# A change to a kernel

A Trainium2 kernel in raw Bass. Each change is traced through the code before it is run; then its result is given, and at the end why.

## The inputs

From the reference program:

~~~python
kernel_name = 'mk_macaron_d1_jaxref_r8_aa1f4d'
~~~

The reference program's inputs, by name, type and shape:

~~~text
L0_attn_x: float32 [4, 512, 256]
L0_attn_W_in: float32 [256, 256]
L0_attn_W_out: float32 [256, 256]
L0_attn_log_A: float32 [32, 8]
L0_attn_W_dt: float32 [32, 256]
L0_attn_b_dt: float32 [32]
L0_ffn_gate_w: float32 [16, 256]
L0_ffn_gate_b: float32 [16]
L0_ffn_w1_shared: float32 [256, 176]
L0_ffn_w2_shared: float32 [176, 256]
L0_ffn_w3_shared: float32 [256, 176]
L0_ffn_w1_routed: float32 [16, 256, 176]
L0_ffn_w2_routed: float32 [16, 176, 256]
L0_ffn_w3_routed: float32 [16, 256, 176]
~~~

## The kernel

This version passes the check below. Parts that the changes do not touch are left out, as marked.

~~~python
import concourse.bass as bass
from concourse import mybir
from contextlib import ExitStack
import numpy as np
B, T, D = 4, 512, 256
H = 176
NE, TOPK = 16, 4
HEADS = 32
P = 128
N = B * T
NT = N // P
DC = D // P
HC = H // 2
HB = H - P
HD = P + 64
NSLOT_MAX = (N * TOPK + NE * (P - 1)) // P
UN = 4
NS = NSLOT_MAX
NT_TE = -(-NS // UN) * UN
STEPS = NT + NS
LAG_X, LAG_H, LAG_E, LAG_T, LAG_Y = 0, 2, 1, 4, 6
PE_UN = 2 * UN
NHD, NHA = 4, 2
PHASE_HIGHS = {9: (4, 0), 11: (4, 1), 13: (5, 0), 14: (5, 1)}
DVE_UP = (0, 1)
POOL_UP = tuple(e for e in range(NE) if e not in DVE_UP)
LAG_HID = 5
NG = NT // 4
# ... lines 29 to 45 stand in the diff
CHAIN_HIGHS = {1: (6, 7, 8, 9), 5: (10,), 8: (11,)}
PICK_HIGHS = {0: 12, 2: 13, 4: 14, 6: 15}
LATE_AFTER = (6, 8, 10, 12)
ROUTED = ((0, NT - 3), (NT - 3, NT))
LAST_SILU = NT - 4
X_GROUPS = ((0, 4), (4, 8), (8, NT))
EPS = 1e-5
ROUND = float(2 ** 23 * P)
W13 = DC * 2 * H
W2C = 2 * D
WE = W13 + W2C
GS = 2 * H + NE
WSH = DC * GS + W2C
MT = 2
CHUNKS = [(t, t + MT) for t in range(0, NT - MT, MT)] + [(t, t + 1) for t in range(NT - MT, NT)]
NMC = len(CHUNKS)
POOL_CHUNKS = 3
NEXT = [(0, NT - MT), (NT - MT, NT)]
M_LAG = 4
MAMBA_E = 12
# ... lines 66 to 73 left out
def build(nc, x_d, w13r_d, w2r_d, w13s_d, w2s_d, wm_d, cst_d, hcst_d, out_d):
# ... lines 75 to 81 left out
    with ctx:
        def sb(name, shape, dt=f32):
            return ctx.enter_context(nc.sbuf_tensor(name, shape, dt))
        def sem(name):
            return ctx.enter_context(nc.semaphore(name))
        xn_dram = nc.dram_tensor("xn_scratch", (N, D), f32, kind="Internal").ap()
        sh_dram = nc.dram_tensor("shared_scratch", (N, D), f32, kind="Internal").ap()
        hid_dram = nc.dram_tensor("shared_hidden", (N, H), f32, kind="Internal").ap()
        ys_dram = nc.dram_tensor("ys_scratch", (NS * P, D), f32, kind="Internal").ap()
        w_base = -(-nc.sbuf_base // 32) * 32
        w_routed = sb("w_routed", [P, NE, 2, WE], f32r)
        w_shared = sb("w_shared", [P, 2, WSH], f32r)
        raw_routed = [nc.alloc_sbuf_tensor_at(f"raw_routed{g}", [P, 2, 2, WE], f32, offset=w_base + g * 4 * WE * 4)
                      for g in range(NE // 2)]
        raw_shared = nc.alloc_sbuf_tensor_at("raw_shared", [P, 2, WSH], f32, offset=w_base + NE * 2 * WE * 4)
        mroom = nc.alloc_sbuf_tensor_at("mamba_room", [P, (NE - MAMBA_E) * 2 * WE], f32, offset=w_base + MAMBA_E * 2 * WE * 4)
        stage = [sb("stage0", [P, WSH]), sb("stage1", [P, WE])]
        xres = sb("xres", [P, NT, D])
        r_base = -(-nc.sbuf_base // 32) * 32
        ring_r = sb("ring_r", [P, 2048], f32r)
        raw_ring = nc.alloc_sbuf_tensor_at("raw_ring", [P, 2048], f32, offset=r_base)
        ring_f = sb("ring_f", [P, 2048])
# ... lines 104 to 110 stand in the diff
        ring_h = ring_f[:, :].bitcast(f16)
        oh = ring_h[:, 2048:3072].rearrange("p (t k e) -> p t k e", t=NT, k=TOPK)
        prod = ring_f[:, 0:1024].rearrange("p (t k e) -> p t k e", t=NT, k=TOPK)
        pickA = [ring_h[:, b * 512:(b + 1) * 512].rearrange("p (k s) -> p k s", k=TOPK) for b in range(3)]
        picks = ([ring_h[:, 1536 + b * TOPK * NS:1536 + (b + 1) * TOPK * NS] for b in range(4)]
                 + [stage[0][:, 336 + b * TOPK * NS // 2:336 + (b + 1) * TOPK * NS // 2].bitcast(f16) for b in range(2)])
        pickA4, pickB4 = ([p.rearrange("p k s -> p (k s)").rearrange("p (s k) -> p s k", k=TOPK) for p in pickA],
                          [picks[b].rearrange("p (s k) -> p s k", k=TOPK) for b in (0, 2, 4)])
        pickB, pickS = ([picks[b].rearrange("p (k s) -> p k s", k=TOPK) for b in (h, h + 2, 4 + h)] for h in range(2))
        cst = sb("cst", [P, NCST])
        hcst = sb("hcst", [P, NHCST], f16)
        ident = cst[:, C_ID:C_ID + P]
        w2_shared = raw_shared[0:HC, 1, DC * GS:WSH]
# ... lines 124 to 127 left out
        lg = sb("lg", [P, NT, NE])
# ... lines 129 to 133 left out
        rstd = sb("rstd", [P, NT])
        nmr = sb("nmr", [P, NT])
        rt = [stage[0], stage[1]]
        si = sb("si", [P, NT * TOPK], i32)
        wk = sb("wk", [P, NT * TOPK])
        tokidx = sb("tokidx", [P, NS], i32)
        nega = sb("nega", [P, DC])
        hid_room = sb("hid_room", [P, 4 * H])
        hid += [hid_room[:, b * 2 * P:(b + 1) * 2 * P] for b in range(2)]
        r0 = lambda a, b: rt[0][:, a:b]
        r1 = lambda a, b: rt[1][:, a:b]
# ... lines 145 to 149 left out
        rawlg = r1(0, 256)
        by_expert = lambda a: a.rearrange("p (e t) -> p e t", e=NE)
        in_order = lambda a: a.rearrange("p (e t) -> p t e", e=NE)
        by_block = lambda a: a.rearrange("p (t e) -> p t e", e=NE)
        segments, rank = r1(0, 256), r1(0, 256)
        step_up, taken = ring_f[:, 0:256], ring_f[:, 0:256]
        whole_pad = ring_f[:, 0:NE * (NT + 1)].rearrange("p (e t) -> p e t", e=NE)
        counted, nth, waiting = ring_f[:, 272:528], ring_f[:, 272:528], ring_f[:, 0:256]
        current = ring_f[:, 528:528 + NE * NT + 1]
        teq = r1(1128, 1128 + NT_TE).bitcast(f16).rearrange("p (h s) -> p h s", h=2)
        m_w = [stage[0][:, 0:512], stage[0][:, 512:1024], stage[1][:, 0:512]]
        m_xT = [mroom[:, b * 512:(b + 1) * 512] for b in range(2)]
        m_xp = mroom[:, 1024:1536]
        m_xn = [mroom[:, 1536 + b * 512:2048 + b * 512].rearrange("p (t d) -> p t d", t=MT) for b in range(2)]
        m_y = [mroom[:, 2560 + b * 512:3072 + b * 512] for b in range(2)]
        early_rows = [r1(0, D), r1(D, 2 * D), r1(864, 864 + D), lg_room[:, 0:D],
                      raw_shared[:, 0, DC * GS:DC * GS + D], raw_shared[:, 0, DC * GS + D:WSH]]
        cg = [mroom[:, 3584 + b * TOPK * D:3584 + (b + 1) * TOPK * D].rearrange("p (k d) -> p k d", k=TOPK) for b in range(ROOMS)]
        shared_rows = [r0(b * D, (b + 1) * D) for b in range(4)]
        early_stats = r1(1120, 1168).rearrange("p (t s) -> p t s", s=6)
        early_mv = r1(1168, 1184).rearrange("p (t s) -> p t s", s=2)
        early_veps, early_tmp = r1(1184, 1192), r1(1192, 1200)
        cgl = [mroom[:, b * TOPK * D:(b + 1) * TOPK * D].rearrange("p (k d) -> p k d", k=TOPK) for b in range(NT - EARLY_TILES)]
        hidb = [r0(b * H, (b + 1) * H) for b in range(HID_AHEAD)]
        hidb += [mroom[:, 8 * TOPK * D + b * H:8 * TOPK * D + (b + 1) * H] for b in range(8)]
        xT4 = [[ring_r[:, (b * 2 + h) * 256:(b * 2 + h + 1) * 256] for h in range(2)] for b in range(4)]
        late = [w_routed[:, g, 0, :].bitcast(f32) for g in range(MAMBA_E, NE)]
        xn = [[late[(t // 4 + 2 * f) % 4][:, t % 4 * D:(t % 4 + 1) * D] for t in range(NT)] for f in range(2)]
        hidk = ([r1(256, 256 + H)] + [r1(512 + b * H, 512 + (b + 1) * H) for b in range(3)]
                + [r0(336 + b * H, 336 + (b + 1) * H) for b in range(4)]
                + [raw_shared[:, 0, DC * GS + b * H:DC * GS + (b + 1) * H] for b in range(2)]
                + [hid_room[:, b * H:(b + 1) * H] for b in range(4)]
                + [ring_f[:, 1536 + b * H:1536 + (b + 1) * H] for b in range(2)])
        m_t = [ring_f[:, b * 512:(b + 1) * 512] for b in range(2)]
        m_r = [ring_f[:, 1024 + b * 512:1024 + (b + 1) * 512] for b in range(2)]
        pb = [ctx.enter_context(nc.psum_tensor(f"bank{i}", [P, 512], f32)) for i in range(8)]
        p_hS, p_yS = [pb[0], pb[3]], [pb[1], pb[2], pb[4], pb[5]]
        p_hE, p_yE = [pb[4], pb[5], pb[7], pb[2]], [pb[6], pb[3]]
        q_xT, q_xp, q_z, q_y = [pb[3], pb[0]], [pb[4], pb[5], pb[2]], [pb[6], pb[1]], pb[7]
# ... lines 189 to 200 left out
        p_pre, p_tot, p_tok, p_te = (pb[0][:, 0:NT * NE], pb[0][:, NT * NE:2 * NT * NE], pb[1][:, 0:NS],
# ... lines 202 to 215 left out
        s_st = sem("shared_hidden_turned")
        s_hs = sem("shared_hidden_copied")
        s_sy = sem("shared_sums")
        s_sa = sem("shared_added")
        s_we = [sem(f"experts_loaded{i}") for i in range(MAMBA_E // 2)]
        s_wf = [sem(f"late_expert_loaded{i}") for i in range(NE - MAMBA_E)]
        s_wm = sem("mamba_loaded")
        s_shi = sem("shared_high")
        s_slo = sem("shared_low")
        s_whi = sem("weights_high")
        s_whd = sem("weights_high_by_dve")
        s_wla = sem("weights_low_up")
        s_wlo = sem("weights_low_down")
        s_ln = sem("variances_ready")
        s_sd = sem("deviation_ready")
# ... lines 231 to 237 stand in the diff
        s_h = sem("hidden_sums")
        s_lg = sem("logits_copied")
        s_a = sem("hidden_first")
        s_m = sem("hidden_product")
        s_s = sem("hidden_silu")
        s_ht = sem("hidden_transposed")
        s_hhi = sem("hT_high")
        s_hlo = sem("hT_low")
        s_y = sem("y_sums")
        s_yo = sem("y_out")
        s_yw = [sem(f"y_written{b}") for b in range(2)]
        s_sig = sem("sigmoid_ready")
        s_mem = sem("members_ready")
        s_cum = sem("counts_ready")
        s_pk = sem("picks_ready")
        s_pkb = sem("pick_tiles_ready")
        s_pka = sem("pick_slots_ready")
        s_pkd = sem("picks_used")
        s_te = sem("tile_ends_ready")
        s_ted = sem("tile_experts_summed")
        s_rt = sem("tile_experts_ready")
        s_ti = sem("token_indices_ready")
        s_cg = [sem(f"late_rows_gathered{b}") for b in range(ROOMS)]
        s_ct = [[sem(f"last_rows_gathered{b}_{q}") for q in range(TOPK)] for b in range(LATE - ROOMS)]
        s_sf = sem("shared_added_first")
        s_cd = sem("combined")
        s_er = [sem(f"early_row_fetched{r}") for r in range(ROWS)]
        s_ea = sem("early_added")
        s_wo = sem("mamba_out_loaded")
        s_dv = sem("dve_chain")
        s_fin = sem("layer_done")
        s_out = sem("out_written")
        m_s = {n: sem("m_" + n) for n in ("var2", "ln2", "r02", "scale2", "var", "ln", "r0", "scale", "xn", "xt", "xin", "xp", "xps", "z",
                                          "abs", "relu", "exp", "log", "sp", "a", "scan", "y", "res", "neg")}
        def tiles_of(k, ring):
            return -(-(NS - k) // ring)
        def highs(f, e):
            return e - NHD + 1 if f == 0 else NE - NHD + e - MAMBA_E + 1
        def combined_before(f, t):
            return TOPK * (f * LATE + max(0, t - EARLY_TILES))
        def combined_to(f, t):
            pair = t // 2
            if tile_by_tile(f, pair):
                return combined_before(f, t + 1)
            return combined_before(f, 2 * pair) + 2 * (TOPK - 1) + t % 2 + 1
        def gathered(f, t, q):
            i = t - EARLY_TILES
            return (s_cg[i], 16 * TOPK * (f + 1)) if i < ROOMS else (s_ct[i - ROOMS][q], 16 * (f + 1))
        def scaled(c):
            return 1 if c < 2 else 2 if c < 4 else c - 1
        def tiles_before(t):
            return min(NS, 4 * (t + 1) + NE - 1)
# ... lines 290 to 296 stand in the diff
            return f * -(-(EARLY - n % ROWS) // ROWS) + n // ROWS + 1
        def turned(n):
            return p_hE[2 + n % 2 if n < 4 else n % 4]
        def steps_in_picks(t):
            first = SH_ENDS + t * (SH_LAST - SH_ENDS) // NT
            return range(first, SH_ENDS + (t + 1) * (SH_LAST - SH_ENDS) // NT)
        def group(f):
            return 16 * 4 * (f + 1)
        def tile_by_tile(f, pair):
            return f == 1 or pair == NT // 2 - 1
        def tiles(c):
            return range(*CHUNKS[c])
        def part(c, q, u=None):
            w = P * len(tiles(c))
# ... lines 311 to 326 left out
        def pipeline(eng, count, stages, un=UN, looped=None):
            last = max(lag for lag, _ in stages)
# ... lines 329 to 339 left out
        def _(sp):
# ... lines 341 to 357 left out
            def xn_out(f, t):
                sp.wait_ge(s_xn, f * NT + t + 1)
                sp.dma_start(xn_dram[t * P:(t + 1) * P, :], xn[f][t]).then_inc(s_xw[t // 4], 16)
            def y_out(f, i, c):
                j = i * UN + c
                sp.wait_ge(s_yo, f * NS + j + 1)
                sp.dma_start(ys_dram[ds(j * P, P), :], yb[c % 2]).then_inc(s_yw[c % 2], 16)
            def hid_out(f, t):
                sp.wait_ge(s_m, f * STEPS + t + 1)
# ... lines 367 to 374 left out
            def hid_in(t):
                if t >= len(hidb):
                    sp.wait_ge(s_st, (t - len(hidb)) // 2 + 1)
# ... lines 378 to 380 left out
            for f in range(2):
# ... lines 382 to 395 left out
                for k in range(UN if f else 0):
# ... lines 397 to 415 left out
                with sp.Fori(1 if f else SHARED_BEHIND[-1] // UN, NS // UN) as i:
                    for k in range(UN):
                        y_out(f, i, k)
                for j in range(NS // UN * UN, NS):
                    y_out(f, 0, j)
                if f == 0:
                    sp.wait_ge(s_ea, EARLY)
# ... lines 423 to 426 left out
            for t in range(NT):
                sp.wait_ge(s_sa, t // 2 + 1)
                if t >= EARLY_TILES:
                    sp.wait_ge(s_cd, combined_to(1, t))
# ... lines 431 to 433 left out
        def _(pool):
            def low(e, rows, cols):
                return pool.tensor_tensor(w_routed[0:rows, e, 1, cols], raw_routed[e // 2][0:rows, e % 2, 1, cols],
                                          w_routed[0:rows, e, 0, cols].bitcast(f32), ALU.subtract)
# ... lines 438 to 443 left out
                if e in POOL_UP:
                    low(e, P, slice(0, W13)).then_inc(s_wlo, 1)
            def norm(f, t):
                for n, (first, _) in enumerate(X_GROUPS):
                    if f == 0 and t == first:
                        pool.wait_ge(s_nm, n + 1)
                if f == 1:
                    pool.wait_ge(m_s["scale2"], 1 if t < NEXT[0][1] else 2)
                    if t == 0:
                        pool.wait_ge(s_cd, combined_to(0, NT - 1))
                    if t == NT // 2:
                        pool.wait_ge(m_s["res"], NMC)
# ... lines 456 to 466 stand in the diff
                    for b in range(2):
# ... lines 468 to 475 stand in the diff
            def combine(f, t):
                for b in range(2):
                    pool.wait_ge(s_yw[b], written(f, b, tiles_before(t)))
                k = t - EARLY_TILES
                if f == 0:
                    if k >= ROOMS:
# ... lines 482 to 493 stand in the diff
                                            ).then_inc(gathered(f, t, q)[0], 16)
            def normalise(c):
                pool.wait_ge(m_s["scale"], scaled(c))
                pool.wait_ge(m_s["xt"], c - 1)
                for q, t in enumerate(tiles(c)):
                    last = pool.tensor_scalar(m_xn[c % 2][:, q, :], xres[:, t, :], rstd[:, t:t + 1], nmr[:, t:t + 1],
                                              ALU.mult, ALU.add)
                last.then_inc(m_s["xn"], 1)
            for f in range(2):
                for t in range(NT):
                    norm(f, t)
                for e in range(0 if f == 0 else MAMBA_E, NE):
                    low_expert(f, e)
                pool.wait_ge(s_ti, f + 1)
                for g in range(NG):
                    pool.wait_ge(s_xw[g], group(f))
                for j in range(NS):
                    gather(f, j)
                    for n in range(EARLY):
                        if early_after(n) == j:
                            fetch_early(f, n)
# ... lines 515 to 519 stand in the diff
                    combine(f, t)
                for c in range(NMC - POOL_CHUNKS if f == 0 else NMC, NMC):
                    normalise(c)
        @block.scalar
        def _(act):
            def table(n):
                act.add_instruction(mybir.InstLoadActFuncSet(
                    name=nc.get_next_instruction_name(), act_func_set_id=n, engine=mybir.EngineType.Activation))
            def high_up(f, e):
                if e < MAMBA_E:
                    act.wait_ge(s_we[e // 2], 32)
                else:
                    act.wait_ge(s_wf[e - MAMBA_E], 32 * (f + 1))
                    g = (e - MAMBA_E + 2 * f) % NG
                    act.wait_ge(s_xw[g], group(f))
                    act.wait_ge(s_xt, f * STEPS + 4 * g + 4)
# ... lines 536 to 545 left out
            def act_x(base):
                def stage(i, c):
                    n, b = base + i * UN + c, c % 2
                    act.wait_ge(s_xt, n + 1)
                    act.activation(xT[c % 4][0], p_xT[b][:, 0:DC * P], ACT.Copy).then_inc(s_xhi, 1)
                return stage
            def act_ht(f):
                def stage(i, c):
                    n, b = f * NS + i * UN + c, c % 2
                    act.wait_ge(s_ht, n + 1)
                    if f == 1 or not (isinstance(i, int) and c < 2):
                        act.wait_ge(s_y, n - 1)
                    act.activation(hT[b][0], p_hT[b][:, 0:2 * P], ACT.Copy).then_inc(s_hhi, 1)
                return stage
            def act_first(f, base):
                def stage(i, c):
                    n, b = i * UN + c, c % 2
# ... lines 563 to 565 left out
            def act_slot_out(f):
                def stage(i, c):
                    b = c % 2
                    act.wait_ge(s_y, f * NS + i * UN + c + 1)
                    if not (isinstance(i, int) and i * UN + c < 2):
                        act.wait_ge(s_yw[b], 16 * (f * tiles_of(b, 2) + i * (UN // 2) + c // 2))
                    act.activation(yb[b], p_y[b][:, 0:D], ACT.Copy).then_inc(s_yo, 1)
                return stage
            def early_root(g):
                tt = slice(*SCALED[g])
                act.wait_ge(m_s["var"], g + 1)
                act.activation(rstd[:, tt], early_veps[:, tt], ACT.Ln).then_inc(m_s["ln"], 1)
                act.wait_ge(m_s["ln"], g + 1)
                act.activation(rstd[:, tt], rstd[:, tt], ACT.Exp, scale=-0.5).then_inc(m_s["r0"], 1)
            def act_roots(f):
                def stage(i, c):
                    if f == 0 and isinstance(i, int) and c == TABLE_AFTER:
                        table(SET_LN_EXP)
                        early_root(0)
                return stage
            def act_silu(base):
                def stage(i, c):
                    act.wait_ge(s_m, base + i * UN + c + 1)
                    act.activation(hid[c % 4][:, 0:HD + HB], hid[c % 4][:, 0:HD + HB], ACT.Silu).then_inc(s_s, 1)
                return stage
            def xs_high(f, t):
                act.wait_ge(s_xt, f * STEPS + t + 1)
                if t >= 4:
                    act.wait_ge(s_h, f * STEPS + t - 3)
                act.activation(xT4[t % 4][0], p_xA[t % 4][:, 0:DC * P], ACT.Copy).then_inc(s_xhi, 1)
            def silu(f, t):
                act.wait_ge(s_h, f * STEPS + t + 1)
                act.activation(hidk[t], p_hA[t % 4][:, 0:H], ACT.Silu).then_inc(s_a, 1)
            def logits(f, t):
                act.wait_ge(s_h, f * STEPS + t + 1)
# ... lines 601 to 605 left out
            def copy_early(n):
# ... lines 607 to 609 left out
                act.activation(hTe[n % 3], turned(n)[0:HC, 0:2 * P], ACT.Copy).then_inc(s_eh, 1)
# ... lines 611 to 620 left out
            def copy_hidden(pair):
                act.wait_ge(s_st, pair + 1)
                if pair >= 4:
                    act.wait_ge(s_sy, pair - 3)
# ... lines 625 to 633 left out
            for f in range(2):
                base = f * STEPS
# ... lines 636 to 685 left out
                    for g in range(NG):
                        act.wait_ge(s_hw[g], group(0))
                else:
                    for b in range(4):
                        act.wait_ge(s_sw[b], 16 * (NT // 4))
                pipeline(act, NS, [(LAG_H + 1, act_first(f, base)), (LAG_T + 1, act_ht(f)), (LAG_X, act_x(base)),
                                   (LAG_H + 1, act_silu(base)), (LAG_Y + 1, act_slot_out(f)), (LAG_Y + 1, act_roots(f))],
                         looped=EARLY_FIRST)
                for pair in range(NT // 2 if f else 0):
                    copy_hidden(pair)
                if f == 0:
                    act.activation(nega[:, :], cst[:, C_MB:C_MB + DC], ACT.Exp).then_inc(m_s["neg"], 1)
                    act.wait_ge(m_s["neg"], 1)
                    act.activation(nega[:, :], nega[:, :], ACT.Copy, scale=-1.0).then_inc(m_s["neg"], 1)
                    act.wait_ge(m_s["neg"], 2)
                    def root(c):
                        if c == 1:
                            early_root(1)
                        if c < EARLY_TILES // MT:
                            return
                        tt = slice(*CHUNKS[c])
                        act.wait_ge(m_s["var"], scaled(c))
                        act.activation(rstd[:, tt], veps[:, tt], ACT.Ln).then_inc(m_s["ln"], 1)
                        act.wait_ge(m_s["ln"], scaled(c))
                        act.activation(rstd[:, tt], rstd[:, tt], ACT.Exp, scale=-0.5).then_inc(m_s["r0"], 1)
                    def next_root(g):
                        tt = slice(*NEXT[g])
                        act.wait_ge(m_s["var2"], g + 1)
                        act.activation(rstd[:, tt], veps[:, tt], ACT.Ln).then_inc(m_s["ln2"], 1)
                        act.wait_ge(m_s["ln2"], g + 1)
                        act.activation(rstd[:, tt], rstd[:, tt], ACT.Exp, scale=-0.5).then_inc(m_s["r02"], 1)
                    def normalise(c):
                        if c >= NMC - POOL_CHUNKS:
                            return
                        act.wait_ge(m_s["scale"], scaled(c))
                        if c >= 2:
                            act.wait_ge(m_s["xt"], c - 1)
# ... lines 723 to 726 left out
                    def x_in(c):
                        act.wait_ge(m_s["xt"], c + 1)
                        if c >= 2:
                            act.wait_ge(m_s["xp"], c - 1)
                        act.activation(m_xT[c % 2][:, whole(c)], q_xT[c % 2][:, whole(c)], ACT.Copy).then_inc(m_s["xin"], 1)
                    def xp_in(c):
                        act.wait_ge(m_s["xp"], c + 1)
# ... lines 734 to 736 left out
                    def logarithm(c):
                        b = c % 2
                        act.wait_ge(m_s["z"], c + 1)
                        if c == 1:
                            for k in range(2):
                                act.wait_ge(s_yw[k], 16 * tiles_of(k, 2))
# ... lines 743 to 763 left out
        def _(dve):
# ... lines 765 to 786 left out
            def dve_x(base):
                def stage(i, c):
                    b = c % 4
                    dve.wait_ge(s_xhi, base + i * UN + c + 1)
# ... lines 791 to 793 left out
            def dve_ht(f):
                def stage(i, c):
                    b = c % 2
                    dve.wait_ge(s_hhi, f * NS + i * UN + c + 1)
# ... lines 798 to 801 left out
            def dve_product(base):
                def stage(i, c):
                    b = c % 2
                    dve.wait_ge(s_a, base + i * UN + c + 1)
# ... lines 806 to 808 left out
            def xs_low(f, t):
                dve.wait_ge(s_xhi, f * STEPS + t + 1)
                dve.tensor_tensor(xT4[t % 4][1], p_xA[t % 4][:, 0:DC * P], xT4[t % 4][0].bitcast(f32), ALU.subtract
                                  ).then_inc(s_xlo, 1)
            def product(f, t):
                dve.wait_ge(s_a, f * STEPS + t + 1)
# ... lines 815 to 897 left out
            def pick(f, t):
# ... lines 899 to 901 left out
                if f == 1:
                    lo = lohi[:, q].unsqueeze(1)
                    hi = lohi[:, NT * TOPK + t * TOPK:NT * TOPK + (t + 1) * TOPK].unsqueeze(1)
                    dve.tensor_tensor(pickB4[t % 3], i4[:, 0:NS, :], hi.broadcast_to((P, NS, TOPK)), ALU.is_equal
# ... lines 906 to 909 left out
                dve.tensor_tensor(pickB[t % 3], i4[:, 0:NS, 0].unsqueeze(1).broadcast_to((P, TOPK, NS)),
                                  p_hii[:, q].unsqueeze(2).broadcast_to((P, TOPK, NS)), ALU.is_equal).then_inc(s_pkb, 1)
# ... lines 912 to 923 left out
            def add_early(f):
                def stage(i, c):
                    for n in range(EARLY):
# ... lines 927 to 929 left out
            def row_added(f, n):
                t, r = n // TOPK, n % ROWS
                dve.wait_ge(s_er[r], 16 * rows_fetched(f, n))
                if n % TOPK:
                    dve.wait_ge(s_ea, f * EARLY + n)
# ... lines 935 to 938 left out
            def measured(t):
                dve.wait_ge(s_ea, (t + 1) * TOPK)
                return dve.bn_stats(early_stats[:, t, :], xres[:, t, :])
            def spread(g):
                tt = slice(*SCALED[g])
                for t in range(*SCALED[g]):
                    last = dve.bn_aggr(early_mv[:, t, :], early_stats[:, t, :])
                link(last)
                dve.tensor_scalar(early_veps[:, tt], early_mv[:, tt, 1], EPS, None, ALU.add).then_inc(m_s["var"], 1)
# ... lines 948 to 954 left out
                    dve.tensor_tensor(xres[:, t, :], xres[:, t, :], shared_rows[b], ALU.add).then_inc(s_sf, 1)
                return stage
            def measure_early(f):
                def stage(i, c):
                    for t in range(MEASURED if f == 0 else 0):
                        if c == early_step(t * TOPK + TOPK - 1) + 1:
                            mark(measured(t))
                    if f == 0 and c == early_step(SCALED[0][1] * TOPK - 1) + 3:
                        dve.wait_ge(s_dv, chain[0])
                        spread(0)
                return stage
            def add(f, t, q, wait):
                if wait is not None:
                    dve.wait_ge(s_cd, wait)
                dve.wait_ge(*gathered(f, t, q))
                n = t * TOPK + q
                rows = cgl[t - EARLY_TILES] if f else cg[(t - EARLY_TILES) % ROOMS]
                dve.scalar_tensor_tensor(xres[:, t, :], rows[:, q, :], wk[:, n:n + 1], xres[:, t, :],
                                         ALU.mult, ALU.add).then_inc(s_cd, 1)
            def combine_first(pair, halves):
                if tile_by_tile(0, pair):
                    for b in halves:
                        t = 2 * pair + b
                        for q in range(TOPK):
                            add(0, t, q, combined_before(0, t) + q if q else None)
                    return
                done = combined_before(0, 2 * pair)
                for q in range(TOPK):
                    for b in range(2):
                        add(0, 2 * pair + b, q, done + 2 * q + b - 1 if q else None)
            def shared_sum(pair):
                xp = xres[:, 2 * pair:2 * pair + 2, :].rearrange("p o d -> p (o d)")
                dve.wait_ge(s_sy, pair + 1)
                if 2 * pair >= EARLY_TILES:
                    dve.wait_ge(s_cd, combined_to(1, min(2 * pair + 1, NT - 2)))
                dve.scalar_tensor_tensor(xp, p_yS[pair % 4][:, :], 0.5, xp, ALU.mult, ALU.add).then_inc(s_sa, 1)
            def combine_last(t):
# ... lines 992 to 995 left out
                for pair in SUMS_AFTER.get(t, ()):
                    shared_sum(pair)
            newton = [0]
            def newton_on(n, r, v, w, mean, shift, ready, count, done):
# ... lines 1000 to 1010 left out
                else:
                    dve.scalar_tensor_tensor(shift, mean, -1.0, r, ALU.mult, ALU.mult).then_inc(done, 1)
            def newton_step(n, tt, ready, count, done):
                newton_on(n, rstd[:, tt], veps[:, tt], ntmp[:, tt], mv[:, tt, 0], nmr[:, tt], ready, count, done)
            def early_newton(n, g):
                tt = slice(*SCALED[g])
                newton_on(n, rstd[:, tt], early_veps[:, tt], early_tmp[:, tt], early_mv[:, tt, 0], nmr[:, tt],
                          m_s["r0"], g + 1, m_s["scale"])
# ... lines 1019 to 1028 left out
            for f in range(2):
                base = f * STEPS
# ... lines 1031 to 1068 left out
                pipeline(dve, NS, [(LAG_H + 1, dve_product(base)), (LAG_T + 1, add_early(f)), (LAG_T + 1, dve_ht(f)),
                                   (LAG_X, dve_x(base)), (LAG_X, shared_rows_first(f)), (LAG_X, measure_early(f))],
                         looped=EARLY_FIRST if f else 0)
                if f == 0:
                    for n in range(5):
                        early_newton(n, 0)
                for n in range(EARLY):
                    if early_step(n) >= NS + LAG_T + 1:
                        row_added(f, n)
                dve.wait_ge(s_ea, (f + 1) * EARLY)
                if f == 1:
                    for t in range(EARLY_TILES, NT):
                        combine_last(t)
                else:
                    for t in range(MEASURED, EARLY_TILES):
                        last = measured(t)
                    link(last)
                    spread(1)
                    def combined(c):
                        if c < EARLY_TILES // MT:
                            return
                        combine_first(tiles(c)[0] // 2, [t % 2 for t in tiles(c)])
                        dve.wait_ge(s_cd, combined_to(0, tiles(c)[-1]))
                        for t in tiles(c):
                            last = statistics(t)
                        link(last)
                        for t in tiles(c):
                            last = dve.bn_aggr(mv[:, t, :], stats[:, t, :])
                        link(last)
                        tt = slice(*CHUNKS[c])
                        dve.tensor_scalar(veps[:, tt], mv[:, tt, 1], EPS, None, ALU.add).then_inc(m_s["var"], 1)
                    def own_step(n):
                        def stage_of(c):
                            if c == 1:
                                early_newton(n, 1)
                            if c >= EARLY_TILES // MT:
                                newton_step(n, slice(*CHUNKS[c]), m_s["r0"], scaled(c), m_s["scale"])
                        return stage_of
                    def next_step(n):
                        return lambda g: newton_step(n, slice(*NEXT[g]), m_s["r02"], g + 1, m_s["scale2"])
                    own = [own_step(n) for n in range(5)]
                    following = [next_step(n) for n in range(5)]
                    def softplus(c):
                        dve.wait_ge(m_s["log"], c + 1)
                        dve.tensor_tensor(m_t[c % 2][:, whole(c)], m_t[c % 2][:, whole(c)], m_r[c % 2][:, whole(c)], ALU.add).then_inc(m_s["sp"], 1)
                    def scan(c):
                        dve.wait_ge(m_s["a"], c + 1)
                        if c >= 2:
                            dve.wait_ge(m_s["y"], c - 1)
                        if tiles(c)[0] * P % T:
                            dve.wait_ge(m_s["scan"], c)
# ... lines 1120 to 1151 left out
        @block.tensor
        def _(pe):
            def mm3(out, pairs):
                terms = [(a, b) for (a0, a1, b0, b1) in pairs for a, b in ((a0, b0), (a1, b0), (a0, b1))]
                for q, (a, b) in enumerate(terms):
                    last = pe.matmul(out, a, b, start=(q == 0), stop=(q == len(terms) - 1))
                return last
            e_reg = [[pe.alloc_register(f"expert{g}_{k}") for k in range(UN)] for g in range(2)]
            def pe_experts(i, c):
                if c % UN == 0:
                    pe.reg_load(e_reg[c // UN % 2], te[0:1, ds(i * PE_UN + c, UN)])
            def routed_weights(c):
                e = pe.snap(e_reg[c // UN % 2][c % UN], min_val=0, max_val=NE - 1)
# ... lines 1165 to 1172 stand in the diff
                    last.then_inc(s_xt, 1)
                return stage
            def pe_hidden(base):
                def stage(i, c):
                    n, b = base + i * PE_UN + c, c % 2
                    w = routed_weights(c)
                    if isinstance(i, int):
                        pe.wait_ge(s_xlo, n + 1)
                    pe.wait_ge(s_m, n - 1)
                    hi, lo = xT[c % 4]
                    mm3(p_h[b][:, 0:2 * H], [(hi[:, q * P:(q + 1) * P], lo[:, q * P:(q + 1) * P],
                                              w(P, 0, q * 2 * H, 2 * H), w(P, 1, q * 2 * H, 2 * H)) for q in range(DC)]
                        ).then_inc(s_h, 1)
                return stage
            def pe_out(f):
                def stage(i, c):
                    n, b = f * NS + i * PE_UN + c, c % 2
# ... lines 1190 to 1200 left out
                    last.then_inc(s_y, 1)
                return stage
            def pe_ht(f, base):
                def stage(i, c):
                    n, b = base + i * PE_UN + c, c % 2
                    pe.wait_ge(s_s, f * NS + i * PE_UN + c + 1)
                    if f == 1 and isinstance(i, int) and c < 2:
                        pe.wait_ge(s_hlo, NS + c - 1)
# ... lines 1209 to 1212 left out
            def turn_x(f, t):
# ... lines 1214 to 1216 left out
                if t >= 4:
                    pe.wait_ge(s_xlo, f * STEPS + t - 3)
                for q in range(DC):
                    last = pe.transpose(p_xA[t % 4][:, q * P:(q + 1) * P], xn[f][t][:, q * P:(q + 1) * P], ident)
                last.then_inc(s_xt, 1)
            def hidden(f, t):
                pe.wait_ge(s_xlo, f * STEPS + t + 1)
                if t >= 4:
                    pe.wait_ge(s_m, f * STEPS + t - 3)
# ... lines 1226 to 1230 left out
            def turn_early(n):
# ... lines 1232 to 1237 left out
                for q in range(2):
                    last = pe.transpose(turned(n)[0:HC, q * P:(q + 1) * P], hidk[n][:, q * HC:(q + 1) * HC], ident)
# ... lines 1240 to 1257 left out
            def turn_hidden(pair):
# ... lines 1259 to 1265 left out
                last.then_inc(s_st, 1)
            def shared_out(pair):
# ... lines 1268 to 1274 left out
                last.then_inc(s_sy, 1)
# ... lines 1276 to 1296 left out
            for f in range(2):
                base = f * STEPS
# ... lines 1299 to 1324 left out
                pipeline(pe, NS, [(LAG_X, pe_x(f, base)), (LAG_H, pe_hidden(base)), (LAG_Y, pe_out(f)),
                                  (LAG_E, pe_experts), (LAG_T, pe_ht(f, base))], PE_UN)
# ... lines 1327 to 1332 left out
                if f == 0:
                    pe.wait_ge(s_wm, 16)
                    def turn(c):
# ... lines 1336 to 1342 left out
                        last.then_inc(m_s["xt"], 1)
# ... lines 1344 to 1350 left out
                    def inputs(c):
# ... lines 1352 to 1354 left out
                        by_channel(c, q_xp[c % 3], 0, m_xT[c % 2]).then_inc(m_s["xp"], 1)
# ... lines 1356 to 1386 left out
def kernel(**inputs):
    import concourse.bacc as bacc
# ... lines 1389 to 1396 left out
    w13s = np.concatenate([a["L0_ffn_w1_shared"], a["L0_ffn_w3_shared"], a["L0_ffn_gate_w"].T], axis=1)
    w13s = np.ascontiguousarray(w13s.reshape(DC, P, GS).transpose(1, 0, 2)).reshape(P, DC * GS)
    w2s = np.ascontiguousarray(a["L0_ffn_w2_shared"].reshape(2, HC, D).transpose(1, 0, 2)).reshape(HC, W2C)
    hd = D // HEADS
    wm = [a["L0_attn_W_in"].T, np.repeat(a["L0_attn_W_dt"], hd, axis=0).T, a["L0_attn_W_out"].T]
    wm = np.concatenate([w.reshape(DC, P, D).transpose(1, 0, 2).reshape(P, DC * D) for w in wm], axis=1)
    cst, hcst = _constants()
    cst[:, C_GB:C_GB + NE] = a["L0_ffn_gate_b"][None, :]
    cst[:, C_MB:C_MB + DC] = a["L0_attn_log_A"].reshape(DC, P).T
    cst[:, C_MB + DC:C_MB + 2 * DC] = np.repeat(a["L0_attn_b_dt"], hd).reshape(DC, P).T
    arrays = {
        "x_in": a["L0_attn_x"].reshape(N, D), "w13r": w13r, "w2r": w2r, "w13s": w13s, "w2s": w2s,
# ... lines 1409 to 1415 stand in the diff
    build(nc, *args, out)
    r = run_bass_kernel_spmd(nc, [arrays], core_ids=[0])
    return r.results[0]["out"].reshape(B, T, D)
~~~

## The check

Each version is built for the chip and then run in the instruction-level simulator with its race detector on. The run must end, and the outputs must be finite and agree with the reference within bounds. A version can fail by a data race, a semaphore race, a deadlock, NaN or inf, wrong values, a read of memory that it has not written, or a refusal by the build. The simulator fills memory that was never written with NaN and refuses most reads of bytes that still belong to an earlier tile.

## Change 1, to the kernel above

~~~diff
--- before.py
+++ after.py
@@ -26,23 +26,21 @@
 POOL_UP = tuple(e for e in range(NE) if e not in DVE_UP)
 LAG_HID = 5
 NG = NT // 4
-EARLY_TILES = 8
+EARLY_TILES = 12
 EARLY = EARLY_TILES * TOPK
 ROWS = 6
-EARLY_FIRST, EARLY_ADD = 31, 3
+XG = 8
+EARLY_FIRST, IN_LOOP = 35, 32
 LATE = NT - EARLY_TILES
-ROOMS = 6
+LATE_WHOLE = LATE - 2
 SHARED_FIRST, SHARED_ROUND = 6, 8
 SHARED_BEHIND = (0, 5, 13, 21, 32)
-MEASURED = 5
-SCALED = ((0, 4), (4, EARLY_TILES))
+MEASURED = 7
+SCALED = ((0, 4), (4, 8), (8, EARLY_TILES))
 TABLE_AFTER = 76
-SHARED_DONE = [("turned", 1)] + [e for p in range(1, NT // 2) for e in (("turned", p + 1), ("out", p))] + [("out", NT // 2)]
-MAMBA_DONE = (("xt", 1), ("xp", 1), ("z", 1), ("xt", 2), ("xp", 2), ("z", 2), ("xt", 3), ("y", 1), ("xp", 3), ("z", 3),
-              ("xt", 4), ("y", 2), ("xp", 4), ("z", 4), ("xt", 5))
 SH_BEFORE, SH_ENDS, SH_LAST = 1, 12, NT
 HID_AHEAD = 6
-SUMS_AFTER = {9: (0, 1), 10: (2,), 11: (3,), 12: (4,), 13: (5,), 14: (6, 7)}
+SUMS_AFTER = {12: (0, 1), 13: (2, 3), 14: (4, 5, 6, 7)}
 CHAIN_HIGHS = {1: (6, 7, 8, 9), 5: (10,), 8: (11,)}
 PICK_HIGHS = {0: 12, 2: 13, 4: 14, 6: 15}
 LATE_AFTER = (6, 8, 10, 12)
@@ -104,7 +102,8 @@
         ring_x = sb("ring_x", [P, 1024], f32r)
         xT = [[ring[:, (b * 2 + h) * 256:(b * 2 + h + 1) * 256] for h in range(2)] for ring in (ring_r, ring_x) for b in range(2)]
         hT = [[ring_r[:, 1024 + (b * 2 + h) * 256:1024 + (b * 2 + h + 1) * 256] for h in range(2)] for b in range(2)]
-        xg = [ring_f[:, k * D:(k + 1) * D] for k in range(UN)]
+        ring_g = sb("ring_g", [P, (XG - UN) * D])
+        xg = [ring_f[:, k * D:(k + 1) * D] for k in range(UN)] + [ring_g[:, k * D:(k + 1) * D] for k in range(XG - UN)]
         hid = [ring_f[:, 1024 + b * 2 * P:1024 + (b + 1) * 2 * P] for b in range(2)]
         up = [stage[1][:, 512 + b * H:512 + (b + 1) * H] for b in range(2)]
         yb = [ring_f[:, 1536 + b * D:1536 + (b + 1) * D] for b in range(2)]
@@ -164,12 +163,12 @@
         m_y = [mroom[:, 2560 + b * 512:3072 + b * 512] for b in range(2)]
         early_rows = [r1(0, D), r1(D, 2 * D), r1(864, 864 + D), lg_room[:, 0:D],
                       raw_shared[:, 0, DC * GS:DC * GS + D], raw_shared[:, 0, DC * GS + D:WSH]]
-        cg = [mroom[:, 3584 + b * TOPK * D:3584 + (b + 1) * TOPK * D].rearrange("p (k d) -> p k d", k=TOPK) for b in range(ROOMS)]
+        cg = [mroom[:, 3584 + b * TOPK * D:3584 + (b + 1) * TOPK * D].rearrange("p (k d) -> p k d", k=TOPK) for b in range(LATE)]
         shared_rows = [r0(b * D, (b + 1) * D) for b in range(4)]
-        early_stats = r1(1120, 1168).rearrange("p (t s) -> p t s", s=6)
-        early_mv = r1(1168, 1184).rearrange("p (t s) -> p t s", s=2)
-        early_veps, early_tmp = r1(1184, 1192), r1(1192, 1200)
-        cgl = [mroom[:, b * TOPK * D:(b + 1) * TOPK * D].rearrange("p (k d) -> p k d", k=TOPK) for b in range(NT - EARLY_TILES)]
+        early_stats = r1(1120, 1192).rearrange("p (t s) -> p t s", s=6)
+        early_mv = r1(1192, 1216).rearrange("p (t s) -> p t s", s=2)
+        early_veps, early_tmp = hid_room[:, 512:512 + EARLY_TILES], hid_room[:, 528:528 + EARLY_TILES]
+        cgl = [mroom[:, b * TOPK * D:(b + 1) * TOPK * D].rearrange("p (k d) -> p k d", k=TOPK) for b in range(LATE)]
         hidb = [r0(b * H, (b + 1) * H) for b in range(HID_AHEAD)]
         hidb += [mroom[:, 8 * TOPK * D + b * H:8 * TOPK * D + (b + 1) * H] for b in range(8)]
         xT4 = [[ring_r[:, (b * 2 + h) * 256:(b * 2 + h + 1) * 256] for h in range(2)] for b in range(4)]
@@ -231,7 +230,7 @@
         s_nm = sem("norm_scales_ready")
         s_xn = sem("xn_ready")
         s_xw = [sem(f"xn_written{k}") for k in range(NG)]
-        s_g = [sem(f"gathered{k}") for k in range(UN)]
+        s_g = [sem(f"gathered{k}") for k in range(XG)]
         s_xt = sem("x_transposed")
         s_xhi = sem("xT_high")
         s_xlo = sem("xT_low")
@@ -257,8 +256,8 @@
         s_ted = sem("tile_experts_summed")
         s_rt = sem("tile_experts_ready")
         s_ti = sem("token_indices_ready")
-        s_cg = [sem(f"late_rows_gathered{b}") for b in range(ROOMS)]
-        s_ct = [[sem(f"last_rows_gathered{b}_{q}") for q in range(TOPK)] for b in range(LATE - ROOMS)]
+        s_cg = [sem(f"late_rows_gathered{b}") for b in range(LATE_WHOLE)]
+        s_ct = [[sem(f"last_rows_gathered{b}_{q}") for q in range(TOPK)] for b in range(LATE - LATE_WHOLE)]
         s_sf = sem("shared_added_first")
         s_cd = sem("combined")
         s_er = [sem(f"early_row_fetched{r}") for r in range(ROWS)]
@@ -282,17 +281,18 @@
             return combined_before(f, 2 * pair) + 2 * (TOPK - 1) + t % 2 + 1
         def gathered(f, t, q):
             i = t - EARLY_TILES
-            return (s_cg[i], 16 * TOPK * (f + 1)) if i < ROOMS else (s_ct[i - ROOMS][q], 16 * (f + 1))
+            return (s_cg[i], 16 * TOPK * (f + 1)) if i < LATE_WHOLE else (s_ct[i - LATE_WHOLE][q], 16 * (f + 1))
         def scaled(c):
-            return 1 if c < 2 else 2 if c < 4 else c - 1
+            early = EARLY_TILES // MT
+            return c // 2 + 1 if c < early else c - early + 1 + len(SCALED)
         def tiles_before(t):
             return min(NS, 4 * (t + 1) + NE - 1)
         def written(f, b, n):
             return 16 * (f * tiles_of(b, 2) + (n - b + 1) // 2)
         def early_after(n):
-            return max(4 * (n // TOPK) + EARLY_FIRST, EARLY_FIRST + 2 * n)
+            return max(4 * (n // TOPK) + EARLY_FIRST, EARLY_FIRST + 7 * n // 5)
         def early_step(n):
-            return early_after(n) + EARLY_ADD
+            return early_after(n) if n < IN_LOOP else NS + (n - IN_LOOP) * 5 // 8
         def rows_fetched(f, n):
             return f * -(-(EARLY - n % ROWS) // ROWS) + n // ROWS + 1
         def turned(n):
@@ -456,11 +456,11 @@
                 pool.tensor_scalar(xn[f][t], xres[:, t, :], rstd[:, t:t + 1], nmr[:, t:t + 1], ALU.mult, ALU.add
                                    ).then_inc(s_xn, 1)
             def gather(f, j):
-                if j >= UN:
-                    pool.wait_ge(s_xt, f * STEPS + NT + j - UN + 1)
-                pool.indirect_dma_start(xg[j % UN], None, xn_dram,
+                if j >= XG:
+                    pool.wait_ge(s_xt, f * STEPS + NT + j - XG + 1)
+                pool.indirect_dma_start(xg[j % XG], None, xn_dram,
                                         bass.IndirectOffsetOnAxis(ap=tokidx[:, j:j + 1], axis=0)
-                                        ).then_inc(s_g[j % UN], 16)
+                                        ).then_inc(s_g[j % XG], 16)
             def fetch_early(f, n):
                 t, q = divmod(n, TOPK)
                 if q == 0:
@@ -468,27 +468,15 @@
                         pool.wait_ge(s_yw[b], written(f, b, tiles_before(t)))
                 if n >= ROWS:
                     pool.wait_ge(s_ea, f * EARLY + n - ROWS + 1)
-                if early_after(n) >= NS:
-                    pool.wait_ge(s_y, f * NS + NS - EARLY + n - 1)
                 pool.indirect_dma_start(early_rows[n % ROWS], None, ys_dram[0:tiles_before(t) * P, :],
                                         bass.IndirectOffsetOnAxis(ap=si[:, n:n + 1], axis=0)
                                         ).then_inc(s_er[n % ROWS], 16)
             def combine(f, t):
                 for b in range(2):
                     pool.wait_ge(s_yw[b], written(f, b, tiles_before(t)))
-                k = t - EARLY_TILES
-                if f == 0:
-                    if k >= ROOMS:
-                        pool.wait_ge(s_cd, combined_to(f, t - ROOMS))
                 for q in range(TOPK):
                     n = t * TOPK + q
-                    if f == 0 and q % 2 == 0 and 2 * k + q // 2 >= 1:
-                        reached, chunks = MAMBA_DONE[2 * k + q // 2 - 1]
-                        pool.wait_ge(m_s[reached], chunks)
-                    if f == 1 and q % 2 == 0 and 2 * k + q // 2 >= 1:
-                        done, pairs = SHARED_DONE[2 * k + q // 2 - 1]
-                        pool.wait_ge(s_st if done == "turned" else s_sy, pairs)
-                    room = cgl[t - EARLY_TILES] if f else cg[(t - EARLY_TILES) % ROOMS]
+                    room = (cgl if f else cg)[t - EARLY_TILES]
                     pool.indirect_dma_start(room[:, q, :], None, ys_dram[0:tiles_before(t) * P, :],
                                             bass.IndirectOffsetOnAxis(ap=si[:, n:n + 1], axis=0)
                                             ).then_inc(gathered(f, t, q)[0], 16)
@@ -513,7 +501,7 @@
                         if early_after(n) == j:
                             fetch_early(f, n)
                 for n in range(EARLY):
-                    if early_after(n) >= NS:
+                    if n >= IN_LOOP:
                         fetch_early(f, n)
                 pool.wait_ge(s_y, (f + 1) * NS)
                 for t in range(EARLY_TILES, NT):
@@ -699,8 +687,8 @@
                     act.activation(nega[:, :], nega[:, :], ACT.Copy, scale=-1.0).then_inc(m_s["neg"], 1)
                     act.wait_ge(m_s["neg"], 2)
                     def root(c):
-                        if c == 1:
-                            early_root(1)
+                        if c in (1, 3):
+                            early_root(c // 2 + 1)
                         if c < EARLY_TILES // MT:
                             return
                         tt = slice(*CHUNKS[c])
@@ -968,7 +956,7 @@
                     dve.wait_ge(s_cd, wait)
                 dve.wait_ge(*gathered(f, t, q))
                 n = t * TOPK + q
-                rows = cgl[t - EARLY_TILES] if f else cg[(t - EARLY_TILES) % ROOMS]
+                rows = (cgl if f else cg)[t - EARLY_TILES]
                 dve.scalar_tensor_tensor(xres[:, t, :], rows[:, q, :], wk[:, n:n + 1], xres[:, t, :],
                                          ALU.mult, ALU.add).then_inc(s_cd, 1)
             def combine_first(pair, halves):
@@ -1084,6 +1072,7 @@
                         last = measured(t)
                     link(last)
                     spread(1)
+                    spread(2)
                     def combined(c):
                         if c < EARLY_TILES // MT:
                             return
@@ -1099,8 +1088,8 @@
                         dve.tensor_scalar(veps[:, tt], mv[:, tt, 1], EPS, None, ALU.add).then_inc(m_s["var"], 1)
                     def own_step(n):
                         def stage_of(c):
-                            if c == 1:
-                                early_newton(n, 1)
+                            if c in (1, 3):
+                                early_newton(n, c // 2 + 1)
                             if c >= EARLY_TILES // MT:
                                 newton_step(n, slice(*CHUNKS[c]), m_s["r0"], scaled(c), m_s["scale"])
                         return stage_of
@@ -1165,8 +1154,8 @@
                 return lambda rows, h, a, m: w_routed[0:rows, ds(e, 1), h, a:a + m]
             def pe_x(f, base):
                 def stage(i, c):
-                    b, k = c % 2, c % UN
-                    pe.wait_ge(s_g[k], 16 * (f * tiles_of(k, UN) + i * (PE_UN // UN) + c // UN + 1))
+                    b, k = c % 2, c % XG
+                    pe.wait_ge(s_g[k], 16 * (f * tiles_of(k, XG) + i * (PE_UN // XG) + c // XG + 1))
                     pe.wait_ge(s_xlo, base + i * PE_UN + c - 1)
                     for q in range(DC):
                         last = pe.transpose(p_xT[b][:, q * P:(q + 1) * P], xg[k][:, q * P:(q + 1) * P], ident)
@@ -1409,7 +1398,7 @@
         "wm": wm, "cst": cst, "hcst": hcst,
     }
     arrays = {"in_" + k: np.ascontiguousarray(v) for k, v in arrays.items()}
-    nc = bacc.Bacc("TRN2", target_bir_lowering=False, num_devices=1, dynamic_dma_scratch_size=8192)
+    nc = bacc.Bacc("TRN2", target_bir_lowering=False, num_devices=1, dynamic_dma_scratch_size=4096)
     args = [nc.dram_tensor(k, v.shape, mybir.dt.from_np(v.dtype), kind="ExternalInput").ap()
             for k, v in arrays.items()]
     out = nc.dram_tensor("out", (N, D), mybir.dt.float32, kind="ExternalOutput").ap()
~~~

### Trace

**Step 1. Inventory, in diff order.**
- Constants: EARLY_TILES 8→12, so EARLY=48 and LATE=4. XG=8, EARLY_FIRST=35, IN_LOOP=32, LATE_WHOLE=2, MEASURED=7. SCALED has three groups, the two pacing tables are gone, and SUMS_AFTER has a new value.
- `ring_g` is new and `xg` has eight rooms.
- `cg` and `cgl` have four rooms. `early_stats` and `early_mv` grow. `early_veps` and `early_tmp` move to `hid_room`.
- Semaphores: `s_g` 4→8, `s_cg` 6→2, `s_ct` keeps 2x4.
- `gathered`, `scaled`, `early_after` and `early_step` change.
- Pool: `gather` uses ring 8. `fetch_early` loses an `s_y` wait. `combine` loses its room wait and pacing waits. The tail is chosen by `n >= IN_LOOP`.
- ACT `root`, DVE `add`, `spread(2)` and `own_step` change.
- PE `pe_x` indexes by XG.
- The DMA scratch goes 8192→4096.

**Step 2. Sizes.** NS = (8192+2032)//128 = 79 and STEPS = 95. WE = 704+512 = 1216 and WSH = 736+512 = 1248. `ring_g` takes 4*256*4 = 4096 bytes per partition, and the scratch gives back exactly 4096. The SBUF sum is therefore unchanged, as is the semaphore count: +4 for `s_g`, −4 for `s_cg`.

**Step 3. The gather ring.** Gather j≥8 waits `s_xt >= f*95+16+j-7`, which means slot j−8 has been transposed. For j=8 that is 17 in layer 0, the first routed transpose, which read `xg[0]`. For j=78, k=6, the transpose of slot 70 is required. `pe_x` waits `16*(f*tiles_of(k,8)+i*1+c//8+1)`. Slot 8 gives 32 on `s_g[0]`. Slot 78 gives 160 on `s_g[6]`, where tiles_of(6,8)=10. For k=7, tiles_of=9 and the last slot is 71, value 144. In layer 1, k=7 starts at 160, which matches. PE_UN equals XG, so `c % XG` agrees inside the loop body. Layer 1's first gathers come after `pool.wait_ge(s_y, (f + 1) * NS)`.

**Step 4. Do fetches and the two tests agree?** `35 + 7*n//5`: n=0 is 35, n=16 is 57, n=31 is 35+43=78, n=32 is 79. Values below 79 are exactly n<32, and `n >= IN_LOOP` takes the rest. No fetch is lost or doubled, and the values increase strictly.

**Step 5. Can DVE and Pool block each other, now that the add is in the same step as the fetch?** The fetch for tile t needs 4t+19 slots written. The last such slot, 4t+18, is drained by ACT at lag 7, so it needs about gather 4t+25. The fetch comes after gather 35+4t or later, ten slots behind. `s_ea >= n-5` needs only earlier adds. Gather s needs the transpose of s−8, whose own waits lie below it. No cycle is found. In the tail n=32,33 fall at step 79, n=39 at 83 and n=40 at 84. Those at 84 and above go through `if early_step(n) >= NS + LAG_T + 1`. Each number is covered once, if the stage counts steps as that bound implies; its body is left out.

**Step 6. The looped bound.** `looped=EARLY_FIRST if f else 0` becomes 35 while the first add is also at step 35. If blocks of four are rounded down, the loop ends at 35 or earlier and the add is unrolled. Rounded up past 35, it would lose n=0. The body of `pipeline` is left out, so this stays unresolved and carries no finding.

**Step 7. The removed `s_y` wait.** Does it guard bytes? The fetch reads ys rows below tiles_before(t): 51 slots at t=8, 63 at t=11. These are guarded by `s_yw` at `written(...)` on q==0. Its destination is guarded by `s_ea >= f*EARLY+n-ROWS+1`. The removed wait only paced. Row counts: 48/6 = 8 per room, and `rows_fetched` gives offset 8 for f=1.

**Step 8. Late rooms.** `cg` ends at 3584+4*1024 = 7680, below mroom's 9728, and begins where `m_y` ends. Four tiles have four rooms, so the removed `combined_to(f, t - ROOMS)` wait has nothing left to protect. `cgl` covers 0..4096, while `hidb` starts at 8192. Both are written after all `s_y`, so PE has finished with the late weights. The removed MAMBA_DONE waits, in layer 0, name stages that do not touch `cg`, and the removed SHARED_DONE waits, in layer 1, name stages that do not touch `cgl`. In layer 1 `norm` at t=0 waits `s_cd >= combined_to(0,15)` before xn overwrites `cg` bytes. Semaphores: i=0,1 use one count of 64 for four rows, and i=2,3 use separate ones.

**Step 9. Does the smaller descriptor scratch overflow?** A 128-row gather makes about nine descriptors per engine and side. The Trainium skill on hangs names too many descriptors for the Pool carveout as a cause of hangs. With pacing gone, sixteen late gathers may queue. The ring's exact capacity and its back-pressure are not printed, so no overflow is shown.

**Step 10. Statistics rooms.** `early_stats` is 72 = 12*6 and `early_mv` is 24 = 12*2, ending at 1216, the width of stage1. `teq` (1128..1208) overlaps both, as it overlapped the old rooms; its layer 0 use, which supplies the experts PE loads, is over before the pipeline. `early_veps` is 512..524 and `early_tmp` 528..540 in `hid_room` of 704. The routed `hid` rooms end at 512. `hidk` covers these columns, but ACT waits `s_sw[b]` for all four b before its layer 0 pipeline. The first veps write is `spread(0)` at step 56+3=59, behind `dve_x` waits on that pipeline. Layer 1's silu comes after the newton steps through the normalised inputs.

**Step 11. Counts.** CHUNKS has nine entries. `scaled`: c=0,1→1; 2,3→2; 4,5→3; 6→4; 7→5; 8→6. `var` rises 1,2,3 by the spreads, then 4,5,6 by `combined`. ACT issues root group 1 at c=1, group 2 at c=3, chunk 6 next. DVE `own_step` has the same order, so chunk 4 finds scale 3. Tiles 0..6 are measured in the pipe (n=27: step 72+1=73 < 79), and 7..11 after, linked before `spread(1)`. Both spreads write disjoint columns.

**Step 12. Combines.** Layer 0, pair 6: `done` is 0, and combined_to(0,13)=8. Pair 7 starts at combined_before(0,14)=8. Layer 1: `shared_sum(6)` waits 24, and `shared_sum(7)` waits combined_before(1,15)=28. All those adds are issued by t=14. Pairs 0..5 follow `dve.wait_ge(s_ea, (f + 1) * EARLY)`. PE's `shared_out` depends on sums that need late gathers, which no longer wait on it. The order between tile 15's adds and sum 7 lies in lines left out; that placement is unaltered.

**Step 13. Weighing.** No printed line yields a fault. The riskiest new access is the eight-room `xg` ring, closed by `pool.wait_ge(s_xt, f * STEPS + NT + j - XG + 1)`. Residual risks are the loop rounding at 35 and the halved scratch. The forecast is that the version should pass.

Verdict before the run: it passes the check (chance of passing: 77 in 100).

### Result

The version passed the check. It also gave the right result on a Trainium2 chip.

## Why change 1 passed

A near version failed with a data race:

~~~text
RaceCondition: Single-core race (core 0)
WRITE(mamba_room_58) without proper synchronization with prior op READ(w_routed) which is PE instruction #1315, but this WRITE is only synchronized with PE instructions through #1304. The current op is SDMA packets on SWDGE queue 0 (qPoolDynamic) engines 0,1,2,3,4,5,6,7,8,9,10,11,12,13,14,15 (#116 on engine 0).
Prior Instruction I-7845 :  PE Matmult out=[dt.float32@bank3_set:[[512, 128], [1, 352]]] in=[dt.float32r@w_routed_set:R[PE_tmp_7842][[38912, 128], [1, 352]], dt.float32r@ring_x_set+768:[[1024, 128], [1, 128]]] start_tensor_calc=False stop_tensor_calc=False tile_size=(128, 128) tile_position=(0, 0) 
[cut]
~~~

From that version to this one (the hunks that bear on the fault; 9 others are left out):

~~~diff
--- before.py
+++ after.py
@@ -474,11 +475,7 @@
                 for b in range(2):
                     pool.wait_ge(s_yw[b], written(f, b, tiles_before(t)))
-                k = t - EARLY_TILES
-                if f == 0:
-                    if k >= ROOMS:
-                        pool.wait_ge(s_cd, combined_to(f, t - ROOMS))
                 for q in range(TOPK):
                     n = t * TOPK + q
-                    room = cgl[t - EARLY_TILES] if f else cg[(t - EARLY_TILES) % ROOMS]
+                    room = (cgl if f else cg)[t - EARLY_TILES]
                     pool.indirect_dma_start(room[:, q, :], None, ys_dram[0:tiles_before(t) * P, :],
                                             bass.IndirectOffsetOnAxis(ap=si[:, n:n + 1], axis=0)
@@ -505,6 +502,7 @@
                             fetch_early(f, n)
                 for n in range(EARLY):
-                    if early_after(n) >= NS:
+                    if n >= IN_LOOP:
                         fetch_early(f, n)
+                pool.wait_ge(s_y, (f + 1) * NS)
                 for t in range(EARLY_TILES, NT):
                     combine(f, t)
~~~

The easiest place to break is `combine`. It gathers rows into `cg` and `cgl`, views of `mroom`, and `mroom` lies on experts 12 to 15 of `w_routed`. PE reads those weights through a register-chosen expert until its last slot. `pool.wait_ge(s_y, (f + 1) * NS)`, placed just before the `combine` loop, keeps it right: 79 in layer 0, 158 in layer 1. Slot 78's output sum follows every hidden matmul in program order, and the Trainium skill's TensorE page says matmuls complete in that order.

The near version lacks exactly this line. Its other Pool waits seem to stop short. Its `EARLY_TILES` and its gather ring are not printed. With 8 early tiles, as in the kernel above, `written(f, b, tiles_before(t))` covers 51 slots at the first late tile, 8. Gather 78 waits only for the transpose of an earlier slot: slot 74 with a ring of four, slot 70 with a ring of eight. The message agrees. It names an SWDGE write to `mamba_room_58` against a PE read of `w_routed` in I-7845, a 352-column hidden matmul, PE #1315, with the write ordered only through #1304. Whether the write is to `cg` or `cgl` is not named.

In the new version `tiles_before(12)` is 67, so the `s_yw` wait at the first late tile does not reach the last slot either. The rule, that a write needs an ordering after the last read of the same bytes, comes from the message. The overlap comes from the code.

The trace in hindsight. The forecast was right. Step 8 decided it: "both are written after all `s_y`, so PE has finished with the late weights". It gave the reason without quoting the wait, which step 3 had quoted for another purpose. Step 13 ranked the `xg` ring as riskiest, while the near run failed at the late rooms. 

Step 2 took the scratch argument as bytes per partition, which no printed line states. Step 6 rested on the hidden `pipeline` body, and parts of steps 10 and 12 on left-out lines. The pass, and the right chip result, settle for these inputs the doubts about loop rounding at 35, the halved scratch with sixteen queued gathers, and the placement of tile 15's adds.

To carry over. When pacing waits are removed or gather rooms moved in a buffer that aliases weights, find the wait that follows the last register-addressed weight read. Count whether the remaining waits reach the last slot or only an earlier one.
